# Factorization-machine interaction through a two-layer MLP, plus a linear term

A Trainium2 kernel in raw Bass, and a series of changes to it. Each change is traced through the code, then its result is given.

The kernel makes three passes over 16 contraction tiles, computing `sae_features @ emb`, the linear layer and the product of squares, each into eight `psum` banks of 512 columns. Every operand of these passes is split into a float32r leading part and a remainder (`mov_hi`/`mov_lo`, `sta_hi`/`sta_lo`), and three matmuls per block restore precision. The sync queue streams tiles into two-slot raw buffers, the scalar and vector engines make the leading parts and remainders, and the tensor engine multiplies. The banks are then evicted, combined in `act`, passed through two MLP layers whose operands reuse rows of `mov_hi` and `mov_lo`, and added to the linear result in `lin`. Counting semaphores order every hand-over between engines and transfers.

## The reference

~~~python
import numpy as np
import jax
import jax.numpy as jnp
def _softmax(x, axis=-1):
    return jax.nn.softmax(x, axis=axis)
def _gelu(x):
    return jax.nn.gelu(x, approximate=True)
def _silu(x):
    return jax.nn.silu(x)
def _sigmoid(x):
    return jax.nn.sigmoid(x)
def _layernorm(x, axis=-1, eps=1e-05):
    m = jnp.mean(x, axis=axis, keepdims=True)
    v = jnp.var(x, axis=axis, keepdims=True)
    return (x - m) / jnp.sqrt(v + eps)
def _scatter_add(tgt, idx, src, axis=0):
    return tgt.at[idx].add(src)
def _segment_sum(src, seg, n):
    return jax.ops.segment_sum(src, seg, n)
kernel_name = 'mk_rec_standalone_d1_rec_r8_d3ff70'
def setup_inputs(seed: int=0):
    np.random.seed(seed)
    _w = jnp.asarray
    def _rec_inputs():
        import jax
        import jax.numpy as jnp
        _rk = jax.random.key(seed)
        r_sae_features = jax.random.uniform(jax.random.fold_in(_rk, 1), (1024, 2048), jnp.float32, 0.0, 1)
        return r_sae_features
    r_sae_features = _rec_inputs()
    def _L0_rec_setup():
        import jax, jax.numpy as jnp
        import numpy as np
        B, N, D, O = (1024, 2048, 512, 512)
        key = jax.random.key(seed)
        ks = jax.random.split(key, 8)
        s = lambda k, shape, scale: jax.random.normal(k, shape, dtype=jnp.float32) * scale
        return {'sae_features': jax.random.uniform(ks[0], (B, N), dtype=jnp.float32), 'emb': s(ks[1], (N, D), 0.02), 'linear_w': s(ks[2], (O, N), 0.01), 'linear_b': s(ks[3], (O,), 0.01), 'mlp1_w': s(ks[4], (D, D), 0.04), 'mlp1_b': s(ks[5], (D,), 0.01), 'mlp2_w': s(ks[6], (O, D), 0.04), 'mlp2_b': s(ks[7], (O,), 0.01)}
    _L0_rec_all = _L0_rec_setup()
    _L0_rec_in = {k: v for k, v in _L0_rec_all.items() if k in ('emb', 'linear_w', 'linear_b', 'mlp1_w', 'mlp1_b', 'mlp2_w', 'mlp2_b')}
    del _L0_rec_all
    return {'r_sae_features': r_sae_features, 'L0_rec_emb': _L0_rec_in['emb'], 'L0_rec_linear_w': _L0_rec_in['linear_w'], 'L0_rec_linear_b': _L0_rec_in['linear_b'], 'L0_rec_mlp1_w': _L0_rec_in['mlp1_w'], 'L0_rec_mlp1_b': _L0_rec_in['mlp1_b'], 'L0_rec_mlp2_w': _L0_rec_in['mlp2_w'], 'L0_rec_mlp2_b': _L0_rec_in['mlp2_b']}
def reference(r_sae_features, L0_rec_emb, L0_rec_linear_w, L0_rec_linear_b, L0_rec_mlp1_w, L0_rec_mlp1_b, L0_rec_mlp2_w, L0_rec_mlp2_b):
    import jax
    import jax.numpy as jnp
    def _L0_rec_ref(sae_features, emb, linear_w, linear_b, mlp1_w, mlp1_b, mlp2_w, mlp2_b):
        import jax, jax.numpy as jnp
        import numpy as np
        B, N, D, O = (1024, 2048, 512, 512)
        sum_emb = sae_features @ emb
        sum_sq = sae_features * sae_features @ (emb * emb)
        interaction = 0.5 * (sum_emb * sum_emb - sum_sq)
        h = jax.nn.relu(interaction @ mlp1_w.T + mlp1_b)
        interaction_out = h @ mlp2_w.T + mlp2_b
        linear_out = sae_features @ linear_w.T + linear_b
        return linear_out + interaction_out
    y = _L0_rec_ref(r_sae_features, L0_rec_emb, L0_rec_linear_w, L0_rec_linear_b, L0_rec_mlp1_w, L0_rec_mlp1_b, L0_rec_mlp2_w, L0_rec_mlp2_b)
    return y
_drawn_inputs = setup_inputs
def setup_inputs(seed=0):
    import zlib
    import numpy as np
    out = dict(_drawn_inputs(seed))
    spreads = {}
    factors = {}
    for name, (base, spread) in spreads.items():
        noise = np.random.default_rng([zlib.crc32(name.encode()), seed]).standard_normal(out[name].shape)
        drawn = base * np.exp(spread * noise) if base else spread * noise
        out[name] = jnp.asarray(drawn.astype(out[name].dtype))
    for name, factor in factors.items():
        out[name] = (out[name] * factor).astype(out[name].dtype)
    return out
~~~

## The kernel

This version passes the check below.

~~~python
from contextlib import ExitStack
import concourse.bass as bass
from concourse import mybir
F32 = mybir.dt.float32
F32R = mybir.dt.float32r
ALU = mybir.AluOpType
ACT = mybir.ActivationFunctionType
P = 128
EMB, LIN, SQ = range(3)
def build(nc, xT, emb, linT, w1T, w2T, bias, outT):
    KT, _, B = xT.shape
    D = emb.shape[2]
    DT = D // P
    NB = 512
    H = B // NB
    BANKS = DT * H
    assert BANKS == 8 and H == 2 and KT % 2 == 0 and KT >= 16
    W1_AT, W2_AT, HID_AT, U_AT = 0, DT, 2 * DT, 2 * DT + BANKS
    RESULTS = [(j, 0, NB) for j in range(BANKS - 1)] + [(BANKS - 1, 0, NB // 2), (BANKS - 1, NB // 2, NB)]
    WARM_UPS = 9
    with ExitStack() as ctx:
        def sb(name, shape, dt=F32):
            return ctx.enter_context(nc.sbuf_tensor(name, shape, dt))
        def sem(name):
            return ctx.enter_context(nc.semaphore(name))
        mov_hi = sb("mov_hi", [P, H * KT, NB], F32R)
        mov_lo = sb("mov_lo", [P, H * KT, NB], F32R)
        sta_hi = sb("sta_hi", [P, 2, D], F32R)
        sta_lo = sb("sta_lo", [P, 2, D], F32R)
        mov_raw = sb("mov_raw", [P, 2, B])
        sta_raw = sb("sta_raw", [P, 2, D])
        mov_sq = sb("mov_sq", [P, 2, B])
        sta_sq = sb("sta_sq", [P, 2, D])
        w_raw = sb("w_raw", [P, DT, D])
        act = sb("act", [P, BANKS, NB])
        lin = sb("lin", [P, BANKS, NB])
        b_sb = sb("b_sb", [P, 3, DT])
        zeros = sb("zeros", [P, NB], mybir.dt.bfloat16)
        psum = ctx.enter_context(nc.psum_tensor("psum", [P, BANKS, NB], F32))
        sta_loaded = [sem(f"sta_loaded{i}") for i in range(2)]
        mov_loaded = [sem(f"mov_loaded{i}") for i in range(2)]
        w1_loaded = sem("w1_loaded")
        w2_loaded = sem("w2_loaded")
        b_loaded = sem("b_loaded")
        x00_loaded = sem("x00_loaded")
        x00_hi_ready = sem("x00_hi_ready")
        zeros_ready = sem("zeros_ready")
        sta_hi_ready = sem("sta_hi_ready")
        sta_lo_ready = sem("sta_lo_ready")
        tile_done = sem("tile_done")
        x_hi_ready = sem("x_hi_ready")
        x_lo_ready = sem("x_lo_ready")
        x2_ready = sem("x2_ready")
        x2_hi_ready = sem("x2_hi_ready")
        x2_lo_ready = sem("x2_lo_ready")
        e2_ready = sem("e2_ready")
        s_summed = sem("s_summed")
        s_evicted = sem("s_evicted")
        lin_summed = sem("lin_summed")
        lin_evicted = sem("lin_evicted")
        q_summed = sem("q_summed")
        u_ready = sem("u_ready")
        u_hi_ready = sem("u_hi_ready")
        u_lo_ready = sem("u_lo_ready")
        mlp1_summed = sem("mlp1_summed")
        hid_ready = sem("hid_ready")
        hid_hi_ready = sem("hid_hi_ready")
        hid_lo_ready = sem("hid_lo_ready")
        mlp2_summed = sem("mlp2_summed")
        y_ready = sem("y_ready")
        w1_hi_ready = sem("w1_hi_ready")
        w1_lo_ready = sem("w1_lo_ready")
        w2_hi_ready = sem("w2_hi_ready")
        w2_lo_ready = sem("w2_lo_ready")
        stored = sem("stored")
        def pair(ap, k):
            return ap[:, bass.ds(k * H, H), :]
        def loads(k, slot):
            return (k - slot) * 8 + 16
        block = ctx.enter_context(nc.Block())
        @block.sync
        def _(sp):
            def load_sta(src, k, slot, wait=None):
                if wait is not None:
                    sp.wait_ge(sta_lo_ready, wait)
                sp.dma_start(sta_raw[:, slot, :], src[bass.ds(k, 1), :, :].rearrange("a p n -> p (a n)")
                             ).then_inc(sta_loaded[slot], 16)
            def load_mov(k, slot, free=None, wait=None):
                if free is not None:
                    sp.wait_ge(free, wait)
                sp.dma_start(mov_raw[:, slot, :], xT[bass.ds(k, 1), :, :].rearrange("a p n -> p (a n)")
                             ).then_inc(mov_loaded[slot], 16)
            load_sta(emb, 0, 0)
            sp.dma_start(mov_raw[:, 0, NB:], xT[0, :, NB:]).then_inc(mov_loaded[0], 16)
            load_sta(emb, 1, 1)
            load_mov(1, 1)
            sp.dma_start(b_sb[:], bias).then_inc(b_loaded, 16)
            with sp.Fori(1, KT // 2) as pair_no:
                k0 = pair_no * 2
                for i in range(2):
                    load_sta(emb, k0 + i, i, k0 + i - 1)
                    load_mov(k0 + i, i, x_lo_ready, k0 + i - 1)
            with sp.Fori(0, KT // 2) as pair_no:
                k0 = pair_no * 2
                for i in range(2):
                    load_sta(linT, k0 + i, i, k0 + i + KT - 1)
            sp.dma_start(w_raw[:], w1T.rearrange("t p n -> p t n")).then_inc(w1_loaded, 16)
            for k in range(2):
                load_mov(k, k, x_lo_ready, KT + k - 1)
                load_sta(emb, k, k, 2 * KT + k - 1)
            with sp.Fori(1, KT // 2) as pair_no:
                k0 = pair_no * 2
                for i in range(2):
                    load_mov(k0 + i, i, x2_lo_ready, k0 + i - 1)
                    load_sta(emb, k0 + i, i, k0 + i + 2 * KT - 1)
            sp.wait_ge(w1_lo_ready, 1)
            sp.dma_start(w_raw[:], w2T.rearrange("t p n -> p t n")).then_inc(w2_loaded, 16)
            for n, (j, c0, c1) in enumerate(RESULTS):
                h, o = divmod(j, DT)
                sp.wait_ge(y_ready, n + 1)
                sp.dma_start(outT[o, :, h * NB + c0:h * NB + c1], lin[:, j, c0:c1]).then_inc(stored, 16)
            sp.wait_ge(stored, 16 * len(RESULTS))
        @block.tensor
        def _(pe):
            def product(bank, d, sta, slot, mov, at, start, stop):
                return nc.tensor.matmul(psum[:, bank, :], sta[:, slot, d * P:(d + 1) * P],
                                        mov[:, bass.ds(at, 1), :].rearrange("p a n -> p (a n)"),
                                        start=start, stop=stop)
            def use_tile(p, k, slot, mov_hi_sem, mov_lo_sem, first=False, last=False, evicted=None, summed=None):
                pe.wait_ge(sta_hi_ready, k + (p * KT + 1))
                pe.wait_ge(mov_hi_sem, k + 1)
                pe.wait_ge(mov_lo_sem, k + 1)
                pe.wait_ge(sta_lo_ready, k + (p * KT + 1))
                for d in range(DT):
                    if evicted is not None:
                        pe.wait_ge(evicted, H * (d + 1))
                    for h in range(H):
                        product(h * DT + d, d, sta_hi, slot, mov_hi, k * H + h, first, False)
                        product(h * DT + d, d, sta_hi, slot, mov_lo, k * H + h, False, False)
                    for h in range(H):
                        mm = product(h * DT + d, d, sta_lo, slot, mov_hi, k * H + h, False, last)
                        if h == H - 1 and d == DT - 1:
                            mm.then_inc(tile_done, 1)
                        if summed is not None and (h, d) != (H - 1, DT - 1):
                            mm.then_inc(summed, 1)
            pe.wait_ge(zeros_ready, 1)
            for _ in range(WARM_UPS):
                nc.tensor.matmul(psum[:, BANKS - 1, :], zeros[:, 0:P], zeros[:], start=True, stop=True)
            pe.wait_ge(sta_hi_ready, 1)
            for h in range(H):
                pe.wait_ge((x00_hi_ready, x_hi_ready)[h], 1)
                for d in range(DT):
                    product(h * DT + d, d, sta_hi, 0, mov_hi, h, True, False)
            pe.wait_ge(sta_lo_ready, 1)
            for d in range(DT):
                for h in range(H):
                    product(h * DT + d, d, sta_lo, 0, mov_hi, h, False, False)
            pe.wait_ge(x_lo_ready, 1)
            for d in range(DT):
                for h in range(H):
                    mm = product(h * DT + d, d, sta_hi, 0, mov_lo, h, False, False)
            mm.then_inc(tile_done, 1)
            use_tile(EMB, 1, 1, x_hi_ready, x_lo_ready)
            with pe.Fori(1, KT // 2 - 1) as pair_no:
                k0 = pair_no * 2
                for i in range(2):
                    use_tile(EMB, k0 + i, i, x_hi_ready, x_lo_ready)
            use_tile(EMB, KT - 2, 0, x_hi_ready, x_lo_ready)
            use_tile(EMB, KT - 1, 1, x_hi_ready, x_lo_ready, last=True, summed=s_summed)
            use_tile(LIN, 0, 0, x_hi_ready, x_lo_ready, first=True, evicted=s_evicted)
            use_tile(LIN, 1, 1, x_hi_ready, x_lo_ready)
            with pe.Fori(1, KT // 2 - 1) as pair_no:
                k0 = pair_no * 2
                for i in range(2):
                    use_tile(LIN, k0 + i, i, x_hi_ready, x_lo_ready)
            use_tile(LIN, KT - 2, 0, x_hi_ready, x_lo_ready)
            use_tile(LIN, KT - 1, 1, x_hi_ready, x_lo_ready, last=True, summed=lin_summed)
            use_tile(SQ, 0, 0, x2_hi_ready, x2_lo_ready, first=True, evicted=lin_evicted)
            use_tile(SQ, 1, 1, x2_hi_ready, x2_lo_ready)
            with pe.Fori(1, KT // 2 - 1) as pair_no:
                k0 = pair_no * 2
                for i in range(2):
                    use_tile(SQ, k0 + i, i, x2_hi_ready, x2_lo_ready)
            def use_for_bank(h, d, k):
                product(h * DT + d, d, sta_hi, k % 2, mov_hi, k * H + h, False, False)
                product(h * DT + d, d, sta_hi, k % 2, mov_lo, k * H + h, False, False)
                return product(h * DT + d, d, sta_lo, k % 2, mov_hi, k * H + h, False, k == KT - 1)
            for k in (KT - 2, KT - 1):
                pe.wait_ge(sta_hi_ready, SQ * KT + k + 1)
                pe.wait_ge(x2_hi_ready, k + 1)
                pe.wait_ge(x2_lo_ready, k + 1)
                pe.wait_ge(sta_lo_ready, SQ * KT + k + 1)
                for d in range(DT):
                    mm = use_for_bank(0, d, k)
                    if k == KT - 1:
                        mm.then_inc(q_summed, 1)
            for d in range(DT):
                use_for_bank(1, d, KT - 2)
                use_for_bank(1, d, KT - 1).then_inc(q_summed, 1)
            def mlp_bank(o, w_at, at, bank, c0, c1):
                for d in range(DT):
                    for n, (w, m) in enumerate(((mov_hi, mov_hi), (mov_hi, mov_lo), (mov_lo, mov_hi))):
                        mm = nc.tensor.matmul(psum[:, bank, c0:c1], w[:, w_at + d, o * P:(o + 1) * P],
                                              m[:, at + d, c0:c1], start=(d == 0 and n == 0),
                                              stop=(d == DT - 1 and n == 2))
                return mm
            pe.wait_ge(w1_hi_ready, 1)
            pe.wait_ge(w1_lo_ready, 1)
            for h in range(H):
                pe.wait_ge(u_hi_ready, (h + 1) * DT)
                pe.wait_ge(u_lo_ready, (h + 1) * DT)
                for o in range(DT):
                    pe.wait_ge(u_ready, h * DT + o + 1)
                    mlp_bank(o, W1_AT, U_AT + h * DT, h * DT + o, 0, NB).then_inc(mlp1_summed, 1)
            pe.wait_ge(w2_hi_ready, 1)
            pe.wait_ge(w2_lo_ready, 1)
            for j, c0, c1 in RESULTS:
                h, o = divmod(j, DT)
                if (o, c0) == (0, 0):
                    pe.wait_ge(hid_hi_ready, (h + 1) * DT)
                    pe.wait_ge(hid_lo_ready, (h + 1) * DT)
                bank = j
                if c0 > 0:
                    bank = 0
                    pe.wait_ge(y_ready, 1)
                mlp_bank(o, W2_AT, HID_AT + h * DT, bank, c0, c1).then_inc(mlp2_summed, 1)
        @block.scalar
        def _(eng):
            def sta_leading(p, k, slot, wait=True):
                eng.wait_ge(sta_loaded[slot], loads(k, slot) + p * KT * 8)
                if wait:
                    eng.wait_ge(tile_done, k + (p * KT - 1))
                nc.scalar.copy(sta_hi[:, slot, :], sta_raw[:, slot, :]).then_inc(sta_hi_ready, 1)
            def squares(k, slot, reused=True):
                eng.wait_ge(mov_loaded[slot], loads(k, slot) + KT * 8)
                eng.wait_ge(tile_done, k + (KT + 1))
                if reused:
                    eng.wait_ge(x2_lo_ready, k - 1)
                nc.scalar.activation(mov_sq[:, slot, :], mov_raw[:, slot, :], ACT.Square).then_inc(x2_ready, 1)
                nc.scalar.activation(pair(mov_hi, k), mov_raw[:, slot, :].rearrange("p (h n) -> p h n", h=H),
                                     ACT.Square).then_inc(x2_hi_ready, 1)
                eng.wait_ge(sta_loaded[slot], loads(k, slot) + SQ * KT * 8)
                if reused:
                    eng.wait_ge(sta_lo_ready, k + (SQ * KT - 1))
                nc.scalar.activation(sta_sq[:, slot, :], sta_raw[:, slot, :], ACT.Square).then_inc(e2_ready, 1)
                eng.wait_ge(tile_done, k + (SQ * KT - 1))
                nc.scalar.activation(sta_hi[:, slot, :], sta_raw[:, slot, :], ACT.Square
                                     ).then_inc(sta_hi_ready, 1)
            eng.dma_start(mov_raw[:, 0, 0:NB], xT[0, :, 0:NB]).then_inc(x00_loaded, 16)
            eng.wait_ge(x00_loaded, 16)
            nc.scalar.copy(mov_hi[:, 0, :], mov_raw[:, 0, 0:NB]).then_inc(x00_hi_ready, 1)
            eng.wait_ge(sta_hi_ready, 1)
            sta_leading(EMB, 1, 1, wait=False)
            with eng.Fori(1, KT // 2) as pair_no:
                k0 = pair_no * 2
                for i in range(2):
                    sta_leading(EMB, k0 + i, i)
            sta_leading(LIN, 0, 0)
            for n in range(BANKS):
                d, h = divmod(n, H)
                if n < BANKS - 1:
                    eng.wait_ge(s_summed, n + 1)
                else:
                    eng.wait_ge(tile_done, KT)
                nc.scalar.activation(act[:, h * DT + d, :], psum[:, h * DT + d, :], ACT.Square
                                     ).then_inc(s_evicted, 1)
            sta_leading(LIN, 1, 1)
            with eng.Fori(1, KT // 2) as pair_no:
                k0 = pair_no * 2
                for i in range(2):
                    sta_leading(LIN, k0 + i, i)
            for k in range(2):
                squares(k, k, reused=False)
            with eng.Fori(1, KT // 2 - 1) as pair_no:
                k0 = pair_no * 2
                for i in range(2):
                    squares(k0 + i, i)
            eng.wait_ge(w1_loaded, 16)
            nc.scalar.copy(mov_hi[:, W1_AT:W1_AT + DT, :], w_raw[:]).then_inc(w1_hi_ready, 1)
            for k in (KT - 2, KT - 1):
                squares(k, k % 2)
            with eng.Fori(0, BANKS, 1) as j:
                eng.wait_ge(u_ready, j + 1)
                nc.scalar.copy(mov_hi[:, bass.ds(j + U_AT, 1), :], act[:, bass.ds(j, 1), :]).then_inc(u_hi_ready, 1)
            eng.wait_ge(w2_loaded, 16)
            nc.scalar.copy(mov_hi[:, W2_AT:W2_AT + DT, :], w_raw[:]).then_inc(w2_hi_ready, 1)
            eng.wait_ge(b_loaded, 16)
            with eng.Fori(0, H) as half:
                j0 = half * DT
                for o in range(DT):
                    eng.wait_ge(mlp1_summed, j0 + (o + 1))
                    nc.scalar.activation(act[:, bass.ds(j0 + o, 1), :], psum[:, bass.ds(j0 + o, 1), :], ACT.Relu,
                                         bias=b_sb[:, 1, o:o + 1], scale=0.5).then_inc(hid_ready, 1)
                    nc.scalar.activation(mov_hi[:, bass.ds(j0 + (HID_AT + o), 1), :],
                                         psum[:, bass.ds(j0 + o, 1), :], ACT.Relu,
                                         bias=b_sb[:, 1, o:o + 1], scale=0.5).then_inc(hid_hi_ready, 1)
        @block.vector
        def _(dve):
            def sta_rest(p, k, slot, src, wait=True):
                dve.wait_ge(sta_hi_ready, k + (p * KT + 1))
                if p == SQ:
                    dve.wait_ge(e2_ready, k + 1)
                if wait:
                    dve.wait_ge(tile_done, k + (p * KT - 1))
                nc.vector.tensor_tensor(sta_lo[:, slot, :], src[:, slot, :], sta_hi[:, slot, :].bitcast(F32),
                                        ALU.subtract).then_inc(sta_lo_ready, 1)
            def split_x(k, slot, wait=True):
                dve.wait_ge(mov_loaded[slot], loads(k, slot))
                raw = mov_raw[:, slot, :].rearrange("p (h n) -> p h n", h=H)
                nc.vector.tensor_copy(pair(mov_hi, k), raw).then_inc(x_hi_ready, 1)
                sta_rest(EMB, k, slot, sta_raw, wait)
                dve.wait_ge(x_hi_ready, k + 1)
                nc.vector.tensor_tensor(pair(mov_lo, k), raw, pair(mov_hi, k).bitcast(F32),
                                        ALU.subtract).then_inc(x_lo_ready, 1)
            def x2_rest(k, slot):
                dve.wait_ge(x2_ready, k + 1)
                dve.wait_ge(x2_hi_ready, k + 1)
                nc.vector.tensor_tensor(pair(mov_lo, k), mov_sq[:, slot, :].rearrange("p (h n) -> p h n", h=H),
                                        pair(mov_hi, k).bitcast(F32), ALU.subtract).then_inc(x2_lo_ready, 1)
            nc.vector.memset(zeros[:], 0.0).then_inc(zeros_ready, 1)
            dve.wait_ge(sta_loaded[0], 16)
            nc.vector.tensor_copy(sta_hi[:, 0, :], sta_raw[:, 0, :]).then_inc(sta_hi_ready, 1)
            dve.wait_ge(mov_loaded[0], 16)
            nc.vector.tensor_copy(mov_hi[:, 1, :], mov_raw[:, 0, NB:]).then_inc(x_hi_ready, 1)
            sta_rest(EMB, 0, 0, sta_raw, wait=False)
            dve.wait_ge(x00_hi_ready, 1)
            dve.wait_ge(x_hi_ready, 1)
            nc.vector.tensor_tensor(pair(mov_lo, 0), mov_raw[:, 0, :].rearrange("p (h n) -> p h n", h=H),
                                    pair(mov_hi, 0).bitcast(F32), ALU.subtract).then_inc(x_lo_ready, 1)
            split_x(1, 1, wait=False)
            with dve.Fori(1, KT // 2) as pair_no:
                k0 = pair_no * 2
                for i in range(2):
                    split_x(k0 + i, i)
            with dve.Fori(0, KT // 2) as pair_no:
                k0 = pair_no * 2
                for i in range(2):
                    sta_rest(LIN, k0 + i, i, sta_raw)
            x2_rest(0, 0)
            sta_rest(SQ, 0, 0, sta_sq)
            dve.wait_ge(b_loaded, 16)
            for n in range(BANKS):
                d, h = divmod(n, H)
                if n < BANKS - 1:
                    dve.wait_ge(lin_summed, n + 1)
                else:
                    dve.wait_ge(tile_done, 2 * KT)
                nc.vector.tensor_scalar(lin[:, h * DT + d, :], psum[:, h * DT + d, :], b_sb[:, 0, d:d + 1], None,
                                        ALU.add).then_inc(lin_evicted, 1)
            x2_rest(1, 1)
            sta_rest(SQ, 1, 1, sta_sq)
            with dve.Fori(1, KT // 2 - 1) as pair_no:
                k0 = pair_no * 2
                for i in range(2):
                    x2_rest(k0 + i, i)
                    sta_rest(SQ, k0 + i, i, sta_sq)
            dve.wait_ge(w1_hi_ready, 1)
            nc.vector.tensor_tensor(mov_lo[:, W1_AT:W1_AT + DT, :], w_raw[:],
                                    mov_hi[:, W1_AT:W1_AT + DT, :].bitcast(F32), ALU.subtract
                                    ).then_inc(w1_lo_ready, 1)
            for k in (KT - 2, KT - 1):
                x2_rest(k, k % 2)
                sta_rest(SQ, k, k % 2, sta_sq)
            with dve.Fori(0, H) as half:
                j0 = half * DT
                for d in range(DT):
                    dve.wait_ge(q_summed, j0 + (d + 1))
                    bank = bass.ds(j0 + d, 1)
                    nc.vector.tensor_tensor(act[:, bank, :], act[:, bank, :], psum[:, bank, :], ALU.subtract
                                            ).then_inc(u_ready, 1)
                for d in range(DT):
                    dve.wait_ge(u_hi_ready, j0 + (d + 1))
                    at = bass.ds(j0 + (U_AT + d), 1)
                    nc.vector.tensor_tensor(mov_lo[:, at, :], act[:, bass.ds(j0 + d, 1), :],
                                            mov_hi[:, at, :].bitcast(F32), ALU.subtract).then_inc(u_lo_ready, 1)
            dve.wait_ge(w2_hi_ready, 1)
            nc.vector.tensor_tensor(mov_lo[:, W2_AT:W2_AT + DT, :], w_raw[:],
                                    mov_hi[:, W2_AT:W2_AT + DT, :].bitcast(F32), ALU.subtract
                                    ).then_inc(w2_lo_ready, 1)
            with dve.Fori(0, BANKS, 1) as j:
                dve.wait_ge(hid_ready, j + 1)
                dve.wait_ge(hid_hi_ready, j + 1)
                at = bass.ds(j + HID_AT, 1)
                nc.vector.tensor_tensor(mov_lo[:, at, :], act[:, bass.ds(j, 1), :],
                                        mov_hi[:, at, :].bitcast(F32), ALU.subtract).then_inc(hid_lo_ready, 1)
            for n, (j, c0, c1) in enumerate(RESULTS):
                o, bank = j % DT, j if c0 == 0 else 0
                dve.wait_ge(mlp2_summed, n + 1)
                nc.vector.scalar_tensor_tensor(out=lin[:, j, c0:c1], in0=psum[:, bank, c0:c1],
                                               scalar=b_sb[:, 2, o:o + 1], in1=lin[:, j, c0:c1],
                                               op0=ALU.add, op1=ALU.add).then_inc(y_ready, 1)
def kernel(r_sae_features, L0_rec_emb, L0_rec_linear_w, L0_rec_linear_b, L0_rec_mlp1_w, L0_rec_mlp1_b,
           L0_rec_mlp2_w, L0_rec_mlp2_b):
    import numpy as np
    import concourse.bacc as bacc
    from concourse.bass_utils import run_bass_kernel_spmd
    def tiled(a):
        a = np.ascontiguousarray(a)
        return a.reshape(a.shape[0] // P, P, a.shape[1])
    x = np.asarray(r_sae_features)
    biases = np.stack([np.asarray(b) for b in (L0_rec_linear_b, L0_rec_mlp1_b, L0_rec_mlp2_b)])
    O = biases.shape[1]
    arrays = {
        "xT": tiled(x.T),
        "emb": tiled(np.asarray(L0_rec_emb)),
        "linT": tiled(np.asarray(L0_rec_linear_w).T),
        "w1T": tiled(np.asarray(L0_rec_mlp1_w).T),
        "w2T": tiled(np.asarray(L0_rec_mlp2_w).T),
        "bias": np.ascontiguousarray(biases.reshape(3, O // P, P).transpose(2, 0, 1)),
    }
    nc = bacc.Bacc("TRN2", target_bir_lowering=False, num_devices=1)
    ins = [nc.dram_tensor(n, a.shape, mybir.dt.from_np(a.dtype), kind="ExternalInput").ap() for n, a in arrays.items()]
    outT = nc.dram_tensor("outT", (O // P, P, x.shape[0]), F32, kind="ExternalOutput").ap()
    build(nc, *ins, outT)
    r = run_bass_kernel_spmd(nc, [arrays], core_ids=[0])
    return np.ascontiguousarray(r.results[0]["outT"].reshape(O, x.shape[0]).T)
~~~

## The check

Each version is built for the chip and then run in the instruction-level simulator with its race detector on. The run must end, and the outputs must be finite and agree with the reference within bounds. A version can fail by a data race (a PSUM bank conflict among them), a semaphore race, a deadlock, NaN or inf, wrong values, a read of memory that it has not written, or a refusal by the build. The simulator fills memory that was never written with NaN and refuses most reads of bytes that still belong to an earlier tile.

## Change 1, to the kernel above

~~~diff
--- before.py
+++ after.py
@@ -249,7 +249,6 @@
             eng.dma_start(mov_raw[:, 0, 0:NB], xT[0, :, 0:NB]).then_inc(x00_loaded, 16)
             eng.wait_ge(x00_loaded, 16)
             nc.scalar.copy(mov_hi[:, 0, :], mov_raw[:, 0, 0:NB]).then_inc(x00_hi_ready, 1)
-            eng.wait_ge(sta_hi_ready, 1)
             sta_leading(EMB, 1, 1, wait=False)
             with eng.Fori(1, KT // 2) as pair_no:
                 k0 = pair_no * 2
~~~

The change deletes the scalar engine's wait on `sta_hi_ready` that stood before `sta_leading(EMB, 1, 1, wait=False)`. Two things are to be checked: whether `sta_hi_ready` at 1 still means that slot 0 of `sta_hi` is written when the tensor engine first reads it, and whether `sta_rest(EMB, 0, 0, ...)` subtracts from `sta_raw` a finished slot 0 of `sta_hi`.

The vector engine's `nc.vector.tensor_copy(sta_hi[:, 0, :], sta_raw[:, 0, :])` waits for `sta_loaded[0]` at 16 and adds 1 to `sta_hi_ready`. The scalar engine's `sta_leading(EMB, 1, 1, wait=False)` copies slot 1 and adds 1 to the same semaphore. Ahead of it now stand only the waits for `x00_loaded` and `sta_loaded[1]`, each at 16.

These are separate transfers, so slot 1 may be copied first and take the count from 0 to 1. Then `pe.wait_ge(sta_hi_ready, 1)` passes. The next wait, on `x00_hi_ready`, has already been met by the scalar engine, and the first `product(h * DT + d, d, sta_hi, 0, mov_hi, h, True, False)` reads slot 0 before the vector copy has written it.

`sta_rest(EMB, 0, 0, sta_raw, wait=False)` awaits `k + (p * KT + 1)`, which is also 1. Its slot-0 copy is earlier in the same vector queue, but the wait that should show that copy finished can be met by the slot-1 increment. The count 1 has two possible sources, which is a semaphore race.

Verdict: it fails with a semaphore race.

Result: the version failed with a semaphore race.

~~~text
SemaphoreRace: Activation (I-1115) increments semaphore 110:sta_hi_ready from 1 to 2 and is not ordered after PE (I-205)'s wait for it >= 1, which can be met by DVE (I-1408) (incremented it to 1) and also by this update: on hardware the wait may pass after either.
~~~

## Change 2, to the kernel above

~~~diff
--- before.py
+++ after.py
@@ -200,18 +200,19 @@
             def mlp_bank(o, w_at, at, bank, c0, c1):
                 for d in range(DT):
                     for n, (w, m) in enumerate(((mov_hi, mov_hi), (mov_hi, mov_lo), (mov_lo, mov_hi))):
-                        mm = nc.tensor.matmul(psum[:, bank, c0:c1], w[:, w_at + d, o * P:(o + 1) * P],
-                                              m[:, at + d, c0:c1], start=(d == 0 and n == 0),
-                                              stop=(d == DT - 1 and n == 2))
+                        mm = nc.tensor.matmul(psum[:, bass.ds(bank, 1), c0:c1].rearrange("p a n -> p (a n)"),
+                                              w[:, w_at + d, o * P:(o + 1) * P],
+                                              m[:, bass.ds(at + d, 1), c0:c1].rearrange("p a n -> p (a n)"),
+                                              start=(d == 0 and n == 0), stop=(d == DT - 1 and n == 2))
                 return mm
             pe.wait_ge(w1_hi_ready, 1)
             pe.wait_ge(w1_lo_ready, 1)
-            for h in range(H):
-                pe.wait_ge(u_hi_ready, (h + 1) * DT)
-                pe.wait_ge(u_lo_ready, (h + 1) * DT)
+            with pe.Fori(0, H) as half:
+                j0 = half * DT
+                pe.wait_ge(u_hi_ready, j0 + DT)
+                pe.wait_ge(u_lo_ready, j0 + DT)
                 for o in range(DT):
-                    pe.wait_ge(u_ready, h * DT + o + 1)
-                    mlp_bank(o, W1_AT, U_AT + h * DT, h * DT + o, 0, NB).then_inc(mlp1_summed, 1)
+                    mlp_bank(o, W1_AT, j0 + U_AT, j0 + o, 0, NB).then_inc(mlp1_summed, 1)
             pe.wait_ge(w2_hi_ready, 1)
             pe.wait_ge(w2_lo_ready, 1)
             for j, c0, c1 in RESULTS:
~~~

The change turns the first MLP layer's loop over halves into a `pe.Fori` with runtime bank indices and omits the per-bank wait on `u_ready`. Two things are to be checked: whether the `u_hi_ready` and `u_lo_ready` waits order the vector engine's reads of each `psum` bank before `mlp_bank` overwrites it, and whether the `bass.ds` views in `mlp_bank` select the same bank and columns for both layers.

The vector engine reads bank `j` in the subtraction from `act[:, bank, :]` that adds 1 to `u_ready`. The scalar engine waits for `u_ready` at `j + 1`, copies `act` row `j` into `mov_hi` row `j + U_AT`, and adds 1 to `u_hi_ready`. It runs the eight copies in order, so `u_hi_ready` at `j0 + DT` means that `u_ready` had reached `j0 + DT`. On trip 0 the count is 4 and covers the reads of banks 0 to 3; on trip 1 it is 8 and covers banks 4 to 7. Those are exactly the banks `j0 + o` that each trip overwrites, and `u_lo_ready` at the same count covers the remainders.

`psum[:, bass.ds(bank, 1), c0:c1]` has a middle dimension of size 1, and `rearrange("p a n -> p (a n)")` folds it away, leaving columns `c0` to `c1` of one bank. In layer one, `j0 + U_AT + d` gives rows 16 to 19, then 20 to 23. In layer two `bank` and `at` are plain integers, and `bass.ds` of an integer selects the same row as before.

Verdict: it passes the check.

Result: the version passed the check.

## Change 3, on top of change 2

~~~diff
--- before.py
+++ after.py
@@ -17,7 +17,7 @@
     assert BANKS == 8 and H == 2 and KT % 2 == 0 and KT >= 16
     W1_AT, W2_AT, HID_AT, U_AT = 0, DT, 2 * DT, 2 * DT + BANKS
     RESULTS = [(j, 0, NB) for j in range(BANKS - 1)] + [(BANKS - 1, 0, NB // 2), (BANKS - 1, NB // 2, NB)]
-    WARM_UPS = 9
+    WARM_UPS = 6
     with ExitStack() as ctx:
         def sb(name, shape, dt=F32):
             return ctx.enter_context(nc.sbuf_tensor(name, shape, dt))
@@ -44,6 +44,8 @@
         b_loaded = sem("b_loaded")
         x00_loaded = sem("x00_loaded")
         x00_hi_ready = sem("x00_hi_ready")
+        e00_loaded = sem("e00_loaded")
+        e00_hi_ready = sem("e00_hi_ready")
         zeros_ready = sem("zeros_ready")
         sta_hi_ready = sem("sta_hi_ready")
         sta_lo_ready = sem("sta_lo_ready")
@@ -90,7 +92,8 @@
                     sp.wait_ge(free, wait)
                 sp.dma_start(mov_raw[:, slot, :], xT[bass.ds(k, 1), :, :].rearrange("a p n -> p (a n)")
                              ).then_inc(mov_loaded[slot], 16)
-            load_sta(emb, 0, 0)
+            sp.dma_start(mov_raw[:, 0, 0:NB], xT[0, :, 0:NB]).then_inc(x00_loaded, 16)
+            sp.dma_start(sta_raw[:, 0, D // 2:], emb[0, :, D // 2:]).then_inc(sta_loaded[0], 16)
             sp.dma_start(mov_raw[:, 0, NB:], xT[0, :, NB:]).then_inc(mov_loaded[0], 16)
             load_sta(emb, 1, 1)
             load_mov(1, 1)
@@ -146,10 +149,12 @@
             pe.wait_ge(zeros_ready, 1)
             for _ in range(WARM_UPS):
                 nc.tensor.matmul(psum[:, BANKS - 1, :], zeros[:, 0:P], zeros[:], start=True, stop=True)
-            pe.wait_ge(sta_hi_ready, 1)
+            pe.wait_ge(e00_hi_ready, 1)
             for h in range(H):
                 pe.wait_ge((x00_hi_ready, x_hi_ready)[h], 1)
                 for d in range(DT):
+                    if (h, d) == (0, DT // 2):
+                        pe.wait_ge(sta_hi_ready, 1)
                     product(h * DT + d, d, sta_hi, 0, mov_hi, h, True, False)
             pe.wait_ge(sta_lo_ready, 1)
             for d in range(DT):
~~~

The change issues the first tile's loads in halves from the sync queue, lowers `WARM_UPS`, and has the tensor engine wait on the new `e00_hi_ready` before its first products. Two things are to be checked: whether some instruction gives `e00_hi_ready` the increment that the tensor engine awaits, and whether `sta_loaded[0]` at 16 means that all of `sta_raw` slot 0 which the vector engine copies has landed.

`e00_hi_ready` is allocated and then awaited at 1 by the tensor engine. The leading copies raise other counts: `x00_hi_ready` on the scalar engine, `sta_hi_ready` and `x_hi_ready` on the vector engine. The tensor engine would park. For `sta_loaded[0]`, the 16 comes from `sta_raw[:, 0, D // 2:]`, columns 256 to 511, while the vector copy reads all 512, so half its source would be unwritten. Both faults show only after transfers have landed or the run has stalled.

A third is met at the start. The sync queue's first transfer now writes `mov_raw[:, 0, 0:NB]`, and the scalar block still opens with `eng.dma_start(mov_raw[:, 0, 0:NB], xT[0, :, 0:NB])`. Neither has a wait ahead of it, and they sit on different queues, so two unordered writes hit the same 512 columns: a data race. Each adds 16 to `x00_loaded`. The Trainium skill's page "DMA: Bandwidth & Descriptors" says that two transfers in flight on one semaphore can fill each other's count, so the scalar engine's wait for 16 may pass on half-landed data.

Verdict: it fails with a data race.

Result: the version failed with a data race.

~~~text
RaceCondition: Single-core race (core 0)
WRITE(mov_raw) without proper synchronization with prior op WRITE(mov_raw) that updates x00_loaded to 16, but this WRITE only waited on x00_loaded >= 0. Both are SDMA packets (numbered per (queue, engine) ring, over the whole run, in the order their producers registered them): prior is packets on HWDGE queue of SP (qSPDynamicHW) engines 0,1,2,3,4,5,6,7,8,9,10,11,12,13,14,15 (#0 on engine 0); current is packets on HWDGE queue of Activation (qActDynamicHW) engines 0,1,2,3,4,5,6,7,8,9,10,11,12,13,14,15 (#0 on engine 0): different DMA queues, and nothing but a waited semaphore orders packets acros [cut]
[cut]
~~~

## Change 4, on top of change 2

~~~diff
--- before.py
+++ after.py
@@ -17,7 +17,7 @@
     assert BANKS == 8 and H == 2 and KT % 2 == 0 and KT >= 16
     W1_AT, W2_AT, HID_AT, U_AT = 0, DT, 2 * DT, 2 * DT + BANKS
     RESULTS = [(j, 0, NB) for j in range(BANKS - 1)] + [(BANKS - 1, 0, NB // 2), (BANKS - 1, NB // 2, NB)]
-    WARM_UPS = 9
+    WARM_UPS = 6
     with ExitStack() as ctx:
         def sb(name, shape, dt=F32):
             return ctx.enter_context(nc.sbuf_tensor(name, shape, dt))
@@ -44,6 +44,8 @@
         b_loaded = sem("b_loaded")
         x00_loaded = sem("x00_loaded")
         x00_hi_ready = sem("x00_hi_ready")
+        e00_loaded = sem("e00_loaded")
+        e00_hi_ready = sem("e00_hi_ready")
         zeros_ready = sem("zeros_ready")
         sta_hi_ready = sem("sta_hi_ready")
         sta_lo_ready = sem("sta_lo_ready")
@@ -90,10 +92,9 @@
                     sp.wait_ge(free, wait)
                 sp.dma_start(mov_raw[:, slot, :], xT[bass.ds(k, 1), :, :].rearrange("a p n -> p (a n)")
                              ).then_inc(mov_loaded[slot], 16)
-            load_sta(emb, 0, 0)
-            sp.dma_start(mov_raw[:, 0, NB:], xT[0, :, NB:]).then_inc(mov_loaded[0], 16)
-            load_sta(emb, 1, 1)
-            load_mov(1, 1)
+            for k in range(2):
+                load_sta(emb, k, k)
+                load_mov(k, k)
             sp.dma_start(b_sb[:], bias).then_inc(b_loaded, 16)
             with sp.Fori(1, KT // 2) as pair_no:
                 k0 = pair_no * 2
@@ -146,10 +147,12 @@
             pe.wait_ge(zeros_ready, 1)
             for _ in range(WARM_UPS):
                 nc.tensor.matmul(psum[:, BANKS - 1, :], zeros[:, 0:P], zeros[:], start=True, stop=True)
-            pe.wait_ge(sta_hi_ready, 1)
+            pe.wait_ge(e00_hi_ready, 1)
             for h in range(H):
                 pe.wait_ge((x00_hi_ready, x_hi_ready)[h], 1)
                 for d in range(DT):
+                    if (h, d) == (0, DT // 2):
+                        pe.wait_ge(sta_hi_ready, 1)
                     product(h * DT + d, d, sta_hi, 0, mov_hi, h, True, False)
             pe.wait_ge(sta_lo_ready, 1)
             for d in range(DT):
@@ -247,10 +250,9 @@
                 eng.wait_ge(tile_done, k + (SQ * KT - 1))
                 nc.scalar.activation(sta_hi[:, slot, :], sta_raw[:, slot, :], ACT.Square
                                      ).then_inc(sta_hi_ready, 1)
-            eng.dma_start(mov_raw[:, 0, 0:NB], xT[0, :, 0:NB]).then_inc(x00_loaded, 16)
-            eng.wait_ge(x00_loaded, 16)
-            nc.scalar.copy(mov_hi[:, 0, :], mov_raw[:, 0, 0:NB]).then_inc(x00_hi_ready, 1)
-            eng.wait_ge(sta_hi_ready, 1)
+            eng.dma_start(sta_raw[:, 0, 0:D // 2], emb[0, :, 0:D // 2]).then_inc(e00_loaded, 16)
+            eng.wait_ge(sta_loaded[0], 16)
+            nc.scalar.copy(sta_hi[:, 0, D // 2:], sta_raw[:, 0, D // 2:]).then_inc(sta_hi_ready, 1)
             sta_leading(EMB, 1, 1, wait=False)
             with eng.Fori(1, KT // 2) as pair_no:
                 k0 = pair_no * 2
@@ -319,10 +321,13 @@
                 nc.vector.tensor_tensor(pair(mov_lo, k), mov_sq[:, slot, :].rearrange("p (h n) -> p h n", h=H),
                                         pair(mov_hi, k).bitcast(F32), ALU.subtract).then_inc(x2_lo_ready, 1)
             nc.vector.memset(zeros[:], 0.0).then_inc(zeros_ready, 1)
-            dve.wait_ge(sta_loaded[0], 16)
-            nc.vector.tensor_copy(sta_hi[:, 0, :], sta_raw[:, 0, :]).then_inc(sta_hi_ready, 1)
+            dve.wait_ge(x00_loaded, 16)
+            nc.vector.tensor_copy(mov_hi[:, 0, :], mov_raw[:, 0, 0:NB]).then_inc(x00_hi_ready, 1)
+            dve.wait_ge(e00_loaded, 16)
+            nc.vector.tensor_copy(sta_hi[:, 0, 0:D // 2], sta_raw[:, 0, 0:D // 2]).then_inc(e00_hi_ready, 1)
             dve.wait_ge(mov_loaded[0], 16)
             nc.vector.tensor_copy(mov_hi[:, 1, :], mov_raw[:, 0, NB:]).then_inc(x_hi_ready, 1)
+            dve.wait_ge(e00_hi_ready, 1)
             sta_rest(EMB, 0, 0, sta_raw, wait=False)
             dve.wait_ge(x00_hi_ready, 1)
             dve.wait_ge(x_hi_ready, 1)
~~~

The change loads tiles 0 and 1 whole from the sync queue, adds a scalar-queue load of half of `emb` tile 0, and splits the leading copies between scalar and vector engines. Two things are to be checked: whether some transfer raises `x00_loaded` to the 16 that the vector engine awaits, and whether each writer of the first half of `sta_raw` slot 0 is ordered with its other accesses.

At the start `load_sta` raises `sta_loaded[slot]`, `load_mov` raises `mov_loaded[slot]`, the bias transfer raises `b_loaded`, and the scalar queue's transfer raises `e00_loaded`. The transfer that raised `x00_loaded` is deleted by the diff. That count stays at 0, and `dve.wait_ge(x00_loaded, 16)` would hold the vector engine for good. This is a fault, but a deadlock appears only when every other engine has run out of work.

`load_sta(emb, k, k)` at `k` = 0 is the sync queue's first transfer and writes `sta_raw[:, 0, :]`, columns 0 to 511. The scalar engine opens with `eng.dma_start(sta_raw[:, 0, 0:D // 2], emb[0, :, 0:D // 2])`, columns 0 to 255 of the same slot. No wait precedes either, and `eng.wait_ge(sta_loaded[0], 16)` comes after the scalar transfer has been issued.

Those 256 columns therefore have two unordered writers on two queues, a data race met as soon as both are issued. Both carry the same `emb` values, but the race detector refuses the overlap all the same.

Verdict: it fails with a data race.

Result: the version failed with a data race.

~~~text
RaceCondition: Single-core race (core 0)
WRITE(sta_raw) without proper synchronization with prior op WRITE(sta_raw) that updates sta_loaded0 to 16, but this WRITE only waited on sta_loaded0 >= 0. Both are SDMA packets (numbered per (queue, engine) ring, over the whole run, in the order their producers registered them): prior is packets on HWDGE queue of SP (qSPDynamicHW) engines 0,1,2,3,4,5,6,7,8,9,10,11,12,13,14,15 (#0 on engine 0); current is packets on HWDGE queue of Activation (qActDynamicHW) engines 0,1,2,3,4,5,6,7,8,9,10,11,12,13,14,15 (#0 on engine 0): different DMA queues, and nothing but a waited semaphore orders packets acr [cut]
[cut]
~~~

## Change 5, on top of change 2

~~~diff
--- before.py
+++ after.py
@@ -17,7 +17,7 @@
     assert BANKS == 8 and H == 2 and KT % 2 == 0 and KT >= 16
     W1_AT, W2_AT, HID_AT, U_AT = 0, DT, 2 * DT, 2 * DT + BANKS
     RESULTS = [(j, 0, NB) for j in range(BANKS - 1)] + [(BANKS - 1, 0, NB // 2), (BANKS - 1, NB // 2, NB)]
-    WARM_UPS = 9
+    WARM_UPS = 6
     with ExitStack() as ctx:
         def sb(name, shape, dt=F32):
             return ctx.enter_context(nc.sbuf_tensor(name, shape, dt))
@@ -44,6 +44,8 @@
         b_loaded = sem("b_loaded")
         x00_loaded = sem("x00_loaded")
         x00_hi_ready = sem("x00_hi_ready")
+        e00_loaded = sem("e00_loaded")
+        e00_hi_ready = sem("e00_hi_ready")
         zeros_ready = sem("zeros_ready")
         sta_hi_ready = sem("sta_hi_ready")
         sta_lo_ready = sem("sta_lo_ready")
@@ -90,7 +92,8 @@
                     sp.wait_ge(free, wait)
                 sp.dma_start(mov_raw[:, slot, :], xT[bass.ds(k, 1), :, :].rearrange("a p n -> p (a n)")
                              ).then_inc(mov_loaded[slot], 16)
-            load_sta(emb, 0, 0)
+            sp.dma_start(mov_raw[:, 0, 0:NB], xT[0, :, 0:NB]).then_inc(x00_loaded, 16)
+            sp.dma_start(sta_raw[:, 0, D // 2:], emb[0, :, D // 2:]).then_inc(sta_loaded[0], 16)
             sp.dma_start(mov_raw[:, 0, NB:], xT[0, :, NB:]).then_inc(mov_loaded[0], 16)
             load_sta(emb, 1, 1)
             load_mov(1, 1)
@@ -146,10 +149,12 @@
             pe.wait_ge(zeros_ready, 1)
             for _ in range(WARM_UPS):
                 nc.tensor.matmul(psum[:, BANKS - 1, :], zeros[:, 0:P], zeros[:], start=True, stop=True)
-            pe.wait_ge(sta_hi_ready, 1)
+            pe.wait_ge(e00_hi_ready, 1)
             for h in range(H):
                 pe.wait_ge((x00_hi_ready, x_hi_ready)[h], 1)
                 for d in range(DT):
+                    if (h, d) == (0, DT // 2):
+                        pe.wait_ge(sta_hi_ready, 1)
                     product(h * DT + d, d, sta_hi, 0, mov_hi, h, True, False)
             pe.wait_ge(sta_lo_ready, 1)
             for d in range(DT):
@@ -247,10 +252,9 @@
                 eng.wait_ge(tile_done, k + (SQ * KT - 1))
                 nc.scalar.activation(sta_hi[:, slot, :], sta_raw[:, slot, :], ACT.Square
                                      ).then_inc(sta_hi_ready, 1)
-            eng.dma_start(mov_raw[:, 0, 0:NB], xT[0, :, 0:NB]).then_inc(x00_loaded, 16)
-            eng.wait_ge(x00_loaded, 16)
-            nc.scalar.copy(mov_hi[:, 0, :], mov_raw[:, 0, 0:NB]).then_inc(x00_hi_ready, 1)
-            eng.wait_ge(sta_hi_ready, 1)
+            eng.dma_start(sta_raw[:, 0, 0:D // 2], emb[0, :, 0:D // 2]).then_inc(e00_loaded, 16)
+            eng.wait_ge(sta_loaded[0], 16)
+            nc.scalar.copy(sta_hi[:, 0, D // 2:], sta_raw[:, 0, D // 2:]).then_inc(sta_hi_ready, 1)
             sta_leading(EMB, 1, 1, wait=False)
             with eng.Fori(1, KT // 2) as pair_no:
                 k0 = pair_no * 2
@@ -319,10 +323,13 @@
                 nc.vector.tensor_tensor(pair(mov_lo, k), mov_sq[:, slot, :].rearrange("p (h n) -> p h n", h=H),
                                         pair(mov_hi, k).bitcast(F32), ALU.subtract).then_inc(x2_lo_ready, 1)
             nc.vector.memset(zeros[:], 0.0).then_inc(zeros_ready, 1)
-            dve.wait_ge(sta_loaded[0], 16)
-            nc.vector.tensor_copy(sta_hi[:, 0, :], sta_raw[:, 0, :]).then_inc(sta_hi_ready, 1)
+            dve.wait_ge(x00_loaded, 16)
+            nc.vector.tensor_copy(mov_hi[:, 0, :], mov_raw[:, 0, 0:NB]).then_inc(x00_hi_ready, 1)
+            dve.wait_ge(e00_loaded, 16)
+            nc.vector.tensor_copy(sta_hi[:, 0, 0:D // 2], sta_raw[:, 0, 0:D // 2]).then_inc(e00_hi_ready, 1)
             dve.wait_ge(mov_loaded[0], 16)
             nc.vector.tensor_copy(mov_hi[:, 1, :], mov_raw[:, 0, NB:]).then_inc(x_hi_ready, 1)
+            dve.wait_ge(e00_hi_ready, 1)
             sta_rest(EMB, 0, 0, sta_raw, wait=False)
             dve.wait_ge(x00_hi_ready, 1)
             dve.wait_ge(x_hi_ready, 1)
~~~

The change splits the first `emb` tile's load and leading copy into halves across two queues and two engines, and moves the first `mov_hi` copy to the vector engine. Two things are to be checked: whether `e00_hi_ready` and `sta_hi_ready` together cover every column of `sta_hi` slot 0 before it is read, and whether `x00_loaded` and `mov_loaded[0]` cover both halves of `mov_raw` slot 0.

The vector engine writes columns 0 to 255 of `sta_hi` slot 0 and raises `e00_hi_ready`; the scalar engine writes columns 256 to 511 and raises `sta_hi_ready` to 1. The scalar engine's slot-1 copy follows in its own queue and makes the count 2, so 1 always means the second half. The tensor engine waits for `e00_hi_ready` before column blocks `d` 0 and 1, and for `sta_hi_ready` at `(h, d) == (0, DT // 2)`, before blocks 2 and 3. `sta_rest(EMB, 0, 0, sta_raw, wait=False)` runs after waits on both counts.

`x00_loaded` at 16 covers `mov_raw[:, 0, 0:NB]`, and `mov_loaded[0]` at 16 covers `mov_raw[:, 0, NB:]`, one transfer per count. The vector engine awaits each before its copy into `mov_hi` row 0 or row 1, and both before the remainder into `pair(mov_lo, 0)`. The next transfer into this slot, for `k` = 2, waits for `x_lo_ready` at 1, which that remainder raises. The next into `sta_raw` slot 0 waits for `sta_lo_ready` at 1, which follows both half copies.

Verdict: it passes the check.

Result: the version passed the check.

## Change 6, to the kernel above

~~~diff
--- before.py
+++ after.py
@@ -181,49 +181,40 @@
                 k0 = pair_no * 2
                 for i in range(2):
                     use_tile(SQ, k0 + i, i, x2_hi_ready, x2_lo_ready)
-            def use_for_bank(h, d, k):
-                product(h * DT + d, d, sta_hi, k % 2, mov_hi, k * H + h, False, False)
-                product(h * DT + d, d, sta_hi, k % 2, mov_lo, k * H + h, False, False)
-                return product(h * DT + d, d, sta_lo, k % 2, mov_hi, k * H + h, False, k == KT - 1)
-            for k in (KT - 2, KT - 1):
-                pe.wait_ge(sta_hi_ready, SQ * KT + k + 1)
-                pe.wait_ge(x2_hi_ready, k + 1)
-                pe.wait_ge(x2_lo_ready, k + 1)
-                pe.wait_ge(sta_lo_ready, SQ * KT + k + 1)
+            for h in range(H):
                 for d in range(DT):
-                    mm = use_for_bank(0, d, k)
-                    if k == KT - 1:
-                        mm.then_inc(q_summed, 1)
-            for d in range(DT):
-                use_for_bank(1, d, KT - 2)
-                use_for_bank(1, d, KT - 1).then_inc(q_summed, 1)
-            def mlp_bank(o, w_at, at, bank, c0, c1):
-                for d in range(DT):
-                    for n, (w, m) in enumerate(((mov_hi, mov_hi), (mov_hi, mov_lo), (mov_lo, mov_hi))):
-                        mm = nc.tensor.matmul(psum[:, bank, c0:c1], w[:, w_at + d, o * P:(o + 1) * P],
-                                              m[:, at + d, c0:c1], start=(d == 0 and n == 0),
-                                              stop=(d == DT - 1 and n == 2))
-                return mm
+                    for k in (KT - 2, KT - 1):
+                        slot = k % 2
+                        if (h, d) == (0, 0):
+                            pe.wait_ge(sta_hi_ready, SQ * KT + k + 1)
+                            pe.wait_ge(sta_lo_ready, SQ * KT + k + 1)
+                            pe.wait_ge(x2_hi_ready, k + 1)
+                            pe.wait_ge(x2_lo_ready, k + 1)
+                        product(h * DT + d, d, sta_hi, slot, mov_hi, k * H + h, False, False)
+                        product(h * DT + d, d, sta_hi, slot, mov_lo, k * H + h, False, False)
+                        mm = product(h * DT + d, d, sta_lo, slot, mov_hi, k * H + h, False, k == KT - 1)
+                    mm.then_inc(q_summed, 1)
+            def mlp_layer(h, w_at, in_at, in_hi, in_lo, bank_free, summed):
+                for o in range(DT):
+                    j = h * DT + o
+                    pe.wait_ge(bank_free, j + 1)
+                    for d in range(DT):
+                        if o == 0:
+                            pe.wait_ge(in_hi, h * DT + d + 1)
+                            pe.wait_ge(in_lo, h * DT + d + 1)
+                        at = in_at + h * DT + d
+                        for n, (w, m) in enumerate(((mov_hi, mov_hi), (mov_hi, mov_lo), (mov_lo, mov_hi))):
+                            mm = nc.tensor.matmul(psum[:, j, :], w[:, w_at + d, o * P:(o + 1) * P], m[:, at, :],
+                                                  start=(d == 0 and n == 0), stop=(d == DT - 1 and n == 2))
+                    mm.then_inc(summed, 1)
             pe.wait_ge(w1_hi_ready, 1)
             pe.wait_ge(w1_lo_ready, 1)
             for h in range(H):
-                pe.wait_ge(u_hi_ready, (h + 1) * DT)
-                pe.wait_ge(u_lo_ready, (h + 1) * DT)
-                for o in range(DT):
-                    pe.wait_ge(u_ready, h * DT + o + 1)
-                    mlp_bank(o, W1_AT, U_AT + h * DT, h * DT + o, 0, NB).then_inc(mlp1_summed, 1)
+                mlp_layer(h, W1_AT, U_AT, u_hi_ready, u_lo_ready, u_ready, mlp1_summed)
             pe.wait_ge(w2_hi_ready, 1)
             pe.wait_ge(w2_lo_ready, 1)
-            for j, c0, c1 in RESULTS:
-                h, o = divmod(j, DT)
-                if (o, c0) == (0, 0):
-                    pe.wait_ge(hid_hi_ready, (h + 1) * DT)
-                    pe.wait_ge(hid_lo_ready, (h + 1) * DT)
-                bank = j
-                if c0 > 0:
-                    bank = 0
-                    pe.wait_ge(y_ready, 1)
-                mlp_bank(o, W2_AT, HID_AT + h * DT, bank, c0, c1).then_inc(mlp2_summed, 1)
+            for h in range(H):
+                mlp_layer(h, W2_AT, HID_AT, hid_hi_ready, hid_lo_ready, hid_hi_ready, mlp2_summed)
         @block.scalar
         def _(eng):
             def sta_leading(p, k, slot, wait=True):
~~~

The change rewrites the tensor engine's tail with one bank-by-bank squares loop and a shared `mlp_layer`, which computes every second-layer bank whole. Two things are to be checked: whether the increments of `mlp2_summed` match the waits that the vector engine makes over `RESULTS`, and whether each `bank_free` wait in `mlp_layer` orders the last read of a `psum` bank before its overwrite.

`mlp_layer` runs `mm.then_inc(summed, 1)` once per `o`. Two calls of four blocks raise `mlp2_summed` to 8, and the tensor engine's stream then ends. `RESULTS` has nine entries: seven whole banks and two halves of bank 7. The vector engine's loop waits for `n + 1`, so its last trip waits for 9.

The `bank_free` waits hold. In layer one, `u_ready` at `j + 1` follows the vector engine's read of bank `j`. In layer two, `hid_hi_ready` at `j + 1` follows the second Relu's read of that bank, the first Relu being ahead of it in the scalar queue.

The stall closes as follows. `mlp2_summed` stands at 8, and the vector engine waits for 9 at `n` = 8. `y_ready` therefore stands at 8. The sync queue waits for `y_ready` at 9 before its ninth store, and the tensor engine has no work left that could raise the first count. The run cannot end. That ninth trip would also read bank 0 for columns 256 to 511, where bank 7 holds the result, but it never starts.

Verdict: it deadlocks.

Result: the version deadlocked.

~~~text
DeadlockException: Deadlock detected!
simulate(): machine quiescent with 6 timeline(s) still parked — deadlock:
  The program has branches, so an instruction said to be still to come may never run.
  Core 0: DVE is stuck at I-1772 (TensorScalarPtr, kernel.py:380): mlp2_summed (Sem131) is 8 and must be >= 9. Everything found on this core that adds to it has run; PE I-1127 (Matmult, kernel.py:207) is the last in program order.
  Core 0: PL is stuck at I-1786 (EventSemaphore): barrier_Pool_Activation_PE_DVE_SP_gather (Sem96) is 2 and must be >= 4. SP I-1783 (Drain, just after kernel.py:121) would add 1, but comes 2 instructions after I-190, where SP is stuck; 1 more instruction would add to it.
[cut]
~~~

## Change 7, on top of change 5

~~~diff
--- before.py
+++ after.py
@@ -252,10 +252,8 @@
                 eng.wait_ge(tile_done, k + (SQ * KT - 1))
                 nc.scalar.activation(sta_hi[:, slot, :], sta_raw[:, slot, :], ACT.Square
                                      ).then_inc(sta_hi_ready, 1)
-            eng.dma_start(sta_raw[:, 0, 0:D // 2], emb[0, :, 0:D // 2]).then_inc(e00_loaded, 16)
-            eng.wait_ge(sta_loaded[0], 16)
-            nc.scalar.copy(sta_hi[:, 0, D // 2:], sta_raw[:, 0, D // 2:]).then_inc(sta_hi_ready, 1)
-            sta_leading(EMB, 1, 1, wait=False)
+            for k in range(2):
+                sta_leading(EMB, k, k, wait=False)
             with eng.Fori(1, KT // 2) as pair_no:
                 k0 = pair_no * 2
                 for i in range(2):
~~~

The change replaces the scalar engine's half-tile load and half-tile copy with a loop calling `sta_leading` on tiles 0 and 1. Two things are to be checked: whether the vector engine's wait on `e00_loaded` is still met by a transfer into the first half of `sta_raw` slot 0, and whether the scalar and vector engines' writes to `sta_hi` slot 0 are ordered where they overlap.

The diff deletes `eng.dma_start(sta_raw[:, 0, 0:D // 2], emb[0, :, 0:D // 2])`, which raised `e00_loaded`. The sync queue's first transfer into slot 0 is `sta_raw[:, 0, D // 2:]`, columns 256 to 511, counted in `sta_loaded[0]`. Columns 0 to 255 are next written by the load of tile 2, which waits for `sta_lo_ready` at 1. The vector engine raises that only after `dve.wait_ge(e00_loaded, 16)`, so it is parked there with the count at 0.

On `sta_hi` slot 0, the scalar engine's `sta_leading(EMB, k, k, wait=False)` at `k` = 0 writes all 512 columns and the vector copy writes columns 0 to 255. The vector copy stands behind the parked wait, so the overlap is not reached.

What is reached is the scalar copy's read. It waits for `sta_loaded[0]` at `loads(0, 0)` = 16, which the half transfer meets, and then reads `sta_raw[:, 0, :]`. Half of those 512 columns have never been written. This read comes as soon as one transfer lands, while the vector engine's stall becomes a deadlock only after all other work has stopped.

Verdict: it reads memory that it has not written, or goes out of bounds.

Result: the version read memory that it had not written, or went out of bounds.

~~~text
RuntimeError: Attempt to read data for sbuf tensor sta_raw (id: 11) accessed memory that's partially uninitialized
~~~
